# A change to a kernel

A Trainium2 kernel in Tile for eight cores. Each change is traced through the code before it is run; then its result is given, and at the end why.

## The inputs

From the reference program:

~~~python
kernel_name = 'mk_seq_postln_d1_jaxref_r4_b77ff8'
~~~

The reference program's inputs, by name, type and shape, before any split over the cores:

~~~text
L0_attn_x: bfloat16 [4, 1024, 256]
L0_attn_W_in: bfloat16 [256, 1160]
L0_attn_conv_w: bfloat16 [640, 4]
L0_attn_conv_b: bfloat16 [640]
L0_attn_dt_bias: bfloat16 [8]
L0_attn_A_log: bfloat16 [8]
L0_attn_D: bfloat16 [8]
L0_attn_norm_w: bfloat16 [512]
L0_attn_W_out: bfloat16 [512, 256]
L0_ffn_sg: bfloat16 [704, 256]
L0_ffn_su: bfloat16 [704, 256]
L0_ffn_sd: bfloat16 [256, 704]
L0_ffn_rg: bfloat16 [7, 704, 256]
L0_ffn_ru: bfloat16 [7, 704, 256]
L0_ffn_rd: bfloat16 [7, 256, 704]
L0_ffn_wr: bfloat16 [7, 256]
L0_ffn_rb: bfloat16 [7]
~~~

## The kernel

This version passes the check below. Parts that the changes do not touch are left out, as marked.

~~~python
import contextlib
import concourse.bass as bass
import concourse.tile as tile
from concourse import mybir
from concourse.dve_ops import TENSOR_MUL_SAT
from concourse.replica_groups import PhysicalAddress, get_dma_mask_from_physical, logical_to_physical_core_id
F32 = mybir.dt.float32
BF = mybir.dt.bfloat16
I32 = mybir.dt.int32
U32 = mybir.dt.uint32
ACT = mybir.ActivationFunctionType
ALU = mybir.AluOpType
GROUPS = [list(range(8))]
def input_shard_spec():
    return {}
def kernel(tc, ins, outs):
    nc = tc.nc
    V, S, G, T, SP = nc.vector, nc.scalar, nc.gpsimd, nc.tensor, nc.sync
    out = outs[0]
    x_d = ins["L0_attn_x"][:, :, :].flatten_outer_dims()
    with tc.sbuf_pool(name="glob", bufs=1) as gp, tc.psum_pool(name="ps", bufs=1) as pp, contextlib.ExitStack() as stack:
        mstack = contextlib.ExitStack()
# ... lines 23 to 25 left out
        def mm_ps(shape=(128, 512), dt=F32, name="mm"):
            return pp.tile(list(shape), dt, name=name, tag="mm", bufs=4)
        def tp_ps(shape=(128, 512), dt=BF, name="tp"):
            return pp.tile(list(shape), dt, name=name, tag="tp", bufs=2)
        def d_ps(shape=(128, 1024), dt=F32, name="dps"):
            return pp.tile(list(shape), dt, name=name, tag="d", bufs=1)
        epst = gp.tile([128, 1], F32, name="epst")
        def rsq(dst, src, scale=1.0):
            t = wp.tile([128, 1], F32, name="rsqt")
            S.activation(out=t[:], in_=src, func=ACT.Ln, bias=epst[:], scale=scale)
            S.activation(out=dst[:], in_=t[:], func=ACT.Exp, scale=-0.5)
        ET = mybir.EngineType
        stack.enter_context(contextlib.nullcontext())
        ordered = contextlib.ExitStack()
        ordered.enter_context(tc.manual_schedule(engines={ET.PE, ET.Activation, ET.DVE, ET.Pool}))
        idb = gp.tile([128, 128], BF, name="idb")
        G.memset(idb[:], 1.0)
        G.affine_select(out=idb[:], in_=idb[:], pattern=[[-1, 128]], base=0, channel_multiplier=1, compare_op=ALU.is_equal, fill=0.0)
        cbr = cp.tile([128, 640], BF, name="cbr")
        V.memset(cbr[:], 0.0)
        S.preload_act_table_set("natural_log_exp_and_others")
        pid_sp = SP.partition_id()
        cw = cp.tile([128, 5, 4], BF, name="cw")
        S.dma_start(out=cw[:], in_=ins["L0_attn_conv_w"][:, :].rearrange("(t p) k -> p t k", p=128))
        W = bp.tile([128, 2, 1160], BF, name="W")
        Win = ins["L0_attn_W_in"][:, :].rearrange("(k p) n -> p k n", p=128)
        S.dma_start(out=W[:, :, 512:1160], in_=Win[:, :, 512:1160])
        dtb8 = cp.tile([128, 8], BF, name="dtb8")
        S.dma_start(out=dtb8[:], in_=ins["L0_attn_dt_bias"][:].partition_broadcast(128))
        xt = bp.tile([128, 4, 256], BF, name="xt")
        SP.dma_start(out=xt[:], in_=x_d[bass.ds(pid_sp * 512, 512), :].rearrange("(c p) d -> p c d", p=128))
        hal = cp.tile([3, 256], BF, name="hal")
        hb = (pid_sp // 2) * 1024 + (pid_sp % 2) * 509
        SP.dma_start(out=hal[:], in_=x_d[bass.ds(hb, 3), :])
        pidi = cp.tile([128, 1], U32, name="pidi")
        SP.dma_start(out=pidi[:], in_=nc.partition_id_tensor[:, :].partition_broadcast(128))
        alog = cp.tile([128, 8], BF, name="alog")
        SP.dma_start(out=alog[:], in_=ins["L0_attn_A_log"][:].partition_broadcast(128))
        SP.dma_start(out=cbr[0:1, :], in_=ins["L0_attn_conv_b"][:].unsqueeze(0))
        D8 = cp.tile([128, 8], BF, name="D8")
        SP.dma_start(out=D8[:], in_=ins["L0_attn_D"][:].partition_broadcast(128))
        egu = [gp.tile([128, 8, 1408], BF, name=f"egu{k}") for k in range(2)]
        edn = gp.tile([128, 8, 1536], BF, name="edn")
        hall = gp.tile([128, 8, 256], BF, name="hall")
        SP.dma_start(out=W[:, :, 0:512], in_=Win[:, :, 0:512])
        nas = [bp.tile([128, 2, 1536], BF, name=f"na{i}") for i in range(3)]
# ... lines 72 to 74 left out
        shared = [ins[k] for k in ("L0_ffn_sg", "L0_ffn_su", "L0_ffn_sd")]
        def own_load(i, a, dst, part):
            if i == 2:
                SP.dma_start(out=dst.rearrange("p (k i) -> p k i", k=2)[:, :, 0:704], in_=a.rearrange("(k p) i -> p k i", p=128))
            elif part == 0:
                SP.dma_start(out=dst.rearrange("p (t h) -> p t h", t=6)[:, 0:5, :], in_=a[0:640, :].rearrange("(t p) h -> p t h", p=128))
            else:
                SP.dma_start(out=dst.rearrange("p (t h) -> p t h", t=6)[0:64, 5, :], in_=a[640:704, :])
        order = [(0, 0), (1, 0), (0, 1), (1, 1), (2, 0)]
        for i, part in order:
# ... lines 85 to 87 left out
        ga, ua = (nas[i][:, 0, :].rearrange("p (t h) -> p t h", t=6) for i in range(2))
        da = nas[2][:, 0, :].rearrange("p (k i) -> p k i", k=2)
        Wo = bp.tile([128, 4, 256], BF, name="Wo")
        SP.dma_start(out=Wo[:], in_=ins["L0_attn_W_out"][:, :].rearrange("(k p) n -> p k n", p=128))
        nw = cp.tile([128, 4], BF, name="nw")
        SP.dma_start(out=nw[:], in_=ins["L0_attn_norm_w"][:].rearrange("(k p) -> p k", p=128))
        V.memset(epst[:], 1e-5)
        mhalf = gp.tile([128, 1], F32, name="mhalf")
        V.memset(mhalf[:], -0.5)
        onesb = gp.tile([128, 128], BF, name="onesb")
        V.memset(onesb[:], 1.0)
        rb8 = gp.tile([128, 8], BF, name="rb8")
        V.memset(rb8[:], -1e30)
        SP.dma_start(out=rb8[:, 0:7], in_=ins["L0_ffn_rb"][:].partition_broadcast(128))
        wr = gp.tile([128, 256], BF, name="wr")
        V.memset(wr[:], 0.0)
        SP.dma_start(out=wr[0:7, :], in_=ins["L0_ffn_wr"][:, :])
        pio = cp.tile([128, 1], I32, name="pio")
        G.iota(pio[:], pattern=[[0, 1]], base=0, channel_multiplier=1)
        iof = gp.tile([128, 8], F32, name="iof")
        G.iota(iof[:], pattern=[[1, 8]], base=0, channel_multiplier=0, allow_small_or_imprecise_dtypes=True)
        hio3 = cp.tile([128, 8, 128], BF, name="hio")
        hio = hio3[:]
        G.iota(hio, pattern=[[1, 8], [0, 128]], base=0, channel_multiplier=0, allow_small_or_imprecise_dtypes=True)
        mgu = [gp.tile([128, 11, 128], BF, name=f"mgu{k}") for k in range(2)]
        mdn = gp.tile([128, 6, 256], BF, name="mdn")
        G.memset(mdn[64:128, 5, :], 0.0)
        idf = cp.tile([128, 128], F32, name="idf")
        G.tensor_copy(out=idf[:], in_=idb[:])
        e127 = cp.tile([128, 128], F32, name="e127")
        G.memset(e127[:], 1.0)
        G.affine_select(out=e127[:], in_=e127[:], pattern=[[0, 128]], base=-127, channel_multiplier=1, compare_op=ALU.is_equal, fill=0.0)
        maskt = cp.tile([128, 4, 128], BF, name="maskt")
        G.memset(maskt[:], 0.0)
        G.affine_select(out=maskt[:], in_=maskt[:], pattern=[[0, 4], [1, 128]], base=0, channel_multiplier=-1, compare_op=ALU.is_ge, fill=-1e38)
        pb = cp.tile([128, 7], I32, name="pb")
        sh_and = dict(op0=ALU.arith_shift_right, op1=ALU.bitwise_and)
        V.tensor_scalar(out=pb[:, 0:1], in0=pio[:], scalar1=7, scalar2=None, op0=ALU.bitwise_and)
        V.tensor_scalar(out=pb[:, 1:2], in0=pio[:], scalar1=3, scalar2=3, **sh_and)
        V.tensor_scalar(out=pb[:, 2:3], in0=pio[:], scalar1=5, scalar2=None, op0=ALU.arith_shift_right)
        V.tensor_scalar(out=pb[:, 3:4], in0=pio[:], scalar1=3, scalar2=None, op0=ALU.bitwise_and)
        V.tensor_scalar(out=pb[:, 4:5], in0=pio[:], scalar1=3, scalar2=1, **sh_and)
        V.tensor_scalar(out=pb[:, 5:6], in0=pio[:], scalar1=4, scalar2=1, **sh_and)
        V.tensor_scalar(out=pb[:, 6:7], in0=pio[:], scalar1=2, scalar2=1, **sh_and)
        pf = cp.tile([128, 7], F32, name="pf")
        V.tensor_copy(out=pf[:], in_=pb[:])
        mO, m23 = pf[:, 4:5], pf[:, 5:6]
        pinv = cp.tile([128, 2], F32, name="pinv")
        V.tensor_scalar(out=pinv[:], in0=pf[:, 4:6], scalar1=-1.0, scalar2=1.0, op0=ALU.mult, op1=ALU.add)
        mE, m01 = pinv[:, 0:1], pinv[:, 1:2]
        qs = cp.tile([128, 2], F32, name="qs")
        V.scalar_tensor_tensor(out=qs[:, 0:1], in0=pf[:, 2:3], scalar=2.0, in1=pf[:, 6:7], op0=ALU.mult, op1=ALU.add)
        V.scalar_tensor_tensor(out=qs[:, 1:2], in0=pf[:, 1:2], scalar=-100.0, in1=qs[:, 0:1], op0=ALU.mult, op1=ALU.add)
        m4 = cp.tile([128, 4], F32, name="m4")
        chm = cp.tile([128, 4], F32, name="chm")
        chA = cp.tile([128, 4], F32, name="chA")
        chB = cp.tile([128, 4], F32, name="chB")
        V.tensor_scalar(out=m4[:], in0=iof[:, 0:4], scalar1=pf[:, 3:4], scalar2=None, op0=ALU.is_equal)
        V.tensor_scalar(out=chm[:], in0=iof[:, 0:4], scalar1=pf[:, 2:3], scalar2=None, op0=ALU.is_equal)
        V.tensor_scalar(out=chA[:], in0=chm[:], scalar1=m23, scalar2=-1.0, op0=ALU.mult, op1=ALU.mult)
        V.tensor_scalar(out=chB[:], in0=chm[:], scalar1=m01, scalar2=None, op0=ALU.mult)
        d8 = cp.tile([128, 8], F32, name="d8")
        V.tensor_scalar(out=d8[:], in0=iof[:], scalar1=pf[:, 0:1], scalar2=None, op0=ALU.is_equal)
        xT = bp.tile([128, 2, 516], BF, name="xT")
        warm = mm_ps(name="warm")
        for i in range(8):
            T.matmul(warm[:].rearrange("p (a b) -> p a b", a=4), lhsT=idb[:], rhs=idb[:].unsqueeze(1).to_broadcast([128, 4, 128]), start=True, stop=True)
        cwf = cp.tile([128, 5, 4], F32, name="cwf")
        V.tensor_copy(out=cwf[:], in_=cw[:])
        dg = bp.tile([128, 5, 4, 128], BF, name="dg")
        def diag(ts, eng):
            for t in ts:
                for k in range(4):
                    if eng is S:
                        S.activation(out=dg[:, t, k, :], in_=idb[:], func=ACT.Copy, scale=cwf[:, t, k:k + 1])
                    else:
                        eng.tensor_scalar(out=dg[:, t, k, :], in0=idb[:], scalar1=cwf[:, t, k:k + 1], scalar2=None, op0=ALU.mult)
        diag((4, 0), V)
        diag((1, 2), S)
        diag((3,), G)
        Wdt = cp.tile([128, 2, 4, 8], BF, name="Wdt")
        for kt in range(2):
            V.tensor_copy(out=Wdt[:, kt], in_=W[:, kt, 1152:1160].unsqueeze(1).to_broadcast([128, 4, 8]))
        for kt in range(2):
            ps = tp_ps(name="xtp")
            for c in range(4):
                T.transpose(ps[:, c * 128:(c + 1) * 128], xt[:, c, kt * 128:(kt + 1) * 128], idb[:])
            V.tensor_copy(out=xT[:, kt, 3:515], in_=ps[:])
        pdt = mm_ps(shape=(128, 128), name="pdt")
        for c in range(4):
            for kt in range(2):
                T.matmul(pdt[32 * c:32 * c + 32, :], lhsT=Wdt[:, kt].rearrange("p r h -> p (r h)"), rhs=xT[:, kt, 3 + 128 * c:131 + 128 * c], start=(kt == 0), stop=(kt == 1))
        t8 = cp.tile([128, 8], F32, name="t8")
        dtb = cp.tile([128, 1], F32, name="dtb")
        V.tensor_tensor(out=t8[:], in0=d8[:], in1=dtb8[:], op=ALU.mult)
        V.reduce_sum(out=dtb[:], in_=t8[:], axis=mybir.AxisListType.X)
        pidh = cp.tile([128, 1], I32, name="pidh")
        half = cp.tile([128, 1], F32, name="half")
        hm = cp.tile([3, 256], BF, name="hm")
        ph = tp_ps(shape=(128, 2, 4), name="htp")
        V.tensor_scalar(out=pidh[:], in0=pidi[:].bitcast(I32), scalar1=1, scalar2=None, op0=ALU.bitwise_and)
        V.tensor_copy(out=half[:], in_=pidh[:])
        V.tensor_scalar(out=hm[:], in0=hal[:], scalar1=half[0:3, :], scalar2=None, op0=ALU.mult)
        def ct(name, dt=F32):
            return cp.tile([128, 128], dt, name=name)
        Xc = bp.tile([128, 5, 516], BF, name="Xc")
        def inproj_ch(t):
            px = mm_ps(name="pxc")
            for kt in range(2):
                T.matmul(px[:], lhsT=W[:, kt, 512 + 128 * t:640 + 128 * t], rhs=xT[:, kt, 3:515], start=(kt == 0), stop=(kt == 1))
            if t not in (2, 3):
                S.activation(out=Xc[:, t, 3:515], in_=px[:], func=ACT.Copy)
            return px
        av = ct("av")
        S.activation(out=av[:], in_=pdt[:], func=ACT.Abs, bias=dtb[:])
        vp = ct("vp")
        V.tensor_scalar(out=vp[:], in0=pdt[:], scalar1=dtb[:], scalar2=0.0, op0=ALU.add, op1=ALU.max)
        ee = ct("ee")
        S.activation(out=ee[:], in_=av[:], func=ACT.Exp, scale=-1.0)
        lnw = ct("lnw")
        S.activation(out=lnw[:], in_=ee[:], func=ACT.Ln, bias=1.0)
        t8b = cp.tile([128, 8], F32, name="t8b")
        alg = cp.tile([128, 1], F32, name="alg")
        V.tensor_tensor(out=t8b[:], in0=d8[:], in1=alog[:], op=ALU.mult)
        V.reduce_sum(out=alg[:], in_=t8b[:], axis=mybir.AxisListType.X)
        eA = cp.tile([128, 1], F32, name="eA")
        S.activation(out=eA[:], in_=alg[:], func=ACT.Exp)
        inproj_ch(4)
        inproj_ch(0)
        for kt in range(2):
            T.transpose(ph[:, kt, 0:3], hm[:, kt * 128:(kt + 1) * 128], idb[0:3, 0:3])
        V.tensor_copy(out=xT[:, :, 0:3], in_=ph[:, :, 0:3])
        inproj_ch(1)
        phx = tp_ps(shape=(128, 5, 4), dt=F32, name="phx")
        for t in range(5):
            for kt in range(2):
                T.matmul(phx[:, t, 0:3], lhsT=W[:, kt, 512 + 128 * t:640 + 128 * t], rhs=xT[:, kt, 0:3], start=(kt == 0), stop=(kt == 1))
        pxc2 = inproj_ch(2)
        pxc3 = inproj_ch(3)
        ue = ct("ue")
        V.tensor_scalar(out=ue[:], in0=ee[:], scalar1=-0.5, scalar2=1.0, op0=ALU.mult, op1=ALU.add)
        V.tensor_mul(out=ue[:], in0=ue[:], in1=ee[:])
        V.tensor_max(out=ue[:], in0=ue[:], in1=lnw[:])
        dt = ct("dt")
        V.tensor_add(out=dt[:], in0=ue[:], in1=vp[:])
        cum = ct("cum")
        V.tensor_tensor_scan(out=cum[:], data0=dt[:], data1=vp[:], initial=0.0, op0=ALU.add, op1=ALU.max)
        negA = cp.tile([128, 1], F32, name="negA")
        V.tensor_scalar(out=negA[:], in0=eA[:], scalar1=-1.0, scalar2=None, op0=ALU.mult)
        cend = cp.tile([128, 1], F32, name="cend")
        V.tensor_scalar(out=cend[:], in0=cum[:, 127:128], scalar1=negA[:], scalar2=None, op0=ALU.mult)
        ec = ct("ec")
        S.activation(out=ec[:], in_=cum[:], func=ACT.Exp, scale=negA[:])
        dec = ct("dec")
        S.activation(out=dec[:], in_=cum[:], func=ACT.Exp, scale=eA[:], bias=cend[:])
        S.preload_act_table_set("silu_and_others")
        V.tensor_copy(out=Xc[:, :, 0:3], in_=phx[:, :, 0:3])
        V.tensor_copy(out=Xc[:, 2, 3:515], in_=pxc2[:])
        V.tensor_copy(out=Xc[:, 3, 3:515], in_=pxc3[:])
        rm = cp.tile([128, 4], F32, name="rm")
        V.tensor_scalar(out=rm[:], in0=iof[:, 0:4], scalar1=pf[:, 1:2], scalar2=None, op0=ALU.is_equal)
        t4 = ct("t4")
        V.tensor_scalar(out=t4[:], in0=dt[:], scalar1=rm[:, 1:2], scalar2=None, op0=ALU.mult)
        V.scalar_tensor_tensor(out=t4[:], in0=ec[:], scalar=rm[:, 0:1], in1=t4[:], op0=ALU.mult, op1=ALU.add)
        V.tensor_mul(out=dec[:], in0=dec[:], in1=dt[:])
        V.scalar_tensor_tensor(out=t4[:], in0=dec[:], scalar=rm[:, 2:3], in1=t4[:], op0=ALU.mult, op1=ALU.add)
        tm = cp.tile([128, 4, 4, 8], F32, name="tm")
        cd = cp.tile([128, 4, 4], F32, name="cd")
        cpd = cp.tile([128, 4, 4], F32, name="cpd")
        def wtrans(dst, blocks, eng):
            ps = mm_ps(shape=(128, 1024), dt=BF, name="wtp")
            off = 0
            np_ = 128
            for (a, n) in blocks:
                kk, mp = a.shape[0], a.shape[1]
                np_ = min(np_, mp)
                T.transpose(ps[0:mp, off:off + n], a, idb[0:kk, 0:kk])
                off += n
            if eng is S:
                S.activation(out=dst, in_=ps[0:np_, 0:off], func=ACT.Copy)
            else:
                V.tensor_copy(out=dst, in_=ps[0:np_, 0:off])
        def wtrans_gu(kt, e0, e1):
            hs = slice(kt * 128, kt * 128 + 128)
            wtrans(mgu[kt][:, 0:8, :].rearrange("p a b -> p (a b)"), [(w[:, j, hs], 128) for j in range(4) for w in (ga, ua)], e0)
            wtrans(mgu[kt][:, 8:11, :].rearrange("p a b -> p (a b)"), [(w[:, 4, hs], 128) for w in (ga, ua)] + [(w[0:64, 5, hs], 64) for w in (ga, ua)], e1)
        def wtrans_dn():
            wtrans(mdn[:, 0:4, :].rearrange("p a b -> p (a b)"), [(da[:, k, i * 128:(i + 1) * 128], 128) for i in range(4) for k in (0, 1)], S)
            wtrans(mdn[:, 4, :], [(da[:, k, 512:640], 128) for k in (0, 1)], V)
            wtrans(mdn[0:64, 5, :], [(da[:, k, 640:704], 128) for k in (0, 1)], V)
        zs = bp.tile([128, 4, 512], BF, name="zs")
        xs = bp.tile([128, 4, 512], BF, name="xs")
        pc4 = bp.tile([128, 4, 4, 128], BF, name="pc4")
        bcs, cT, gsb, bT = pc4[:, 0], pc4[:, 1], pc4[:, 2], pc4[0:64, 3]
        xdt = bp.tile([128, 4, 512], BF, name="xdt")
        xw = bp.tile([128, 4, 512], BF, name="xw")
        hl = bp.tile([128, 4, 256], F32, name="hl")
        hbuf = bp.tile([128, 256], BF, name="hbuf")
        cTs = bp.tile([128, 4, 4, 128], BF, name="cTs")
        Mt = bp.tile([128, 4, 8, 128], BF, name="Mt")
        Ms = [Mt[:, c] for c in range(4)]
        def conv(c, mid=None):
            pbc = tp_ps(shape=(128, 128), dt=F32, name="pbc")
            T.matmul(pbc[:], lhsT=onesb[:], rhs=cbr[:, 512:640], start=True, stop=False)
            for k in range(4):
                T.matmul(pbc[:], lhsT=Xc[:, 4, 128 * c + k:128 * c + k + 128], rhs=dg[:, 4, k, :], start=False, stop=(k == 3))
            px = mm_ps(name="px")
            T.matmul(px[:], lhsT=onesb[:], rhs=cbr[:, 0:512], start=True, stop=False, skip_group_check=True)
            for t in range(4):
                if t == 2 and mid:
                    mid()
                for k in range(4):
                    T.matmul(px[:, 128 * t:128 * t + 128], lhsT=Xc[:, t, 128 * c + k:128 * c + k + 128], rhs=dg[:, t, k, :], start=False, stop=(k == 3), skip_group_check=True)
            S.activation(out=bcs[:, c, :], in_=pbc[:], func=ACT.Silu)
            S.activation(out=xs[:, c, :], in_=px[:], func=ACT.Silu)
        def zproj(c):
            pz = mm_ps(name="pz")
            for kt in range(2):
                T.matmul(pz[:], lhsT=xT[:, kt, 3 + 128 * c:131 + 128 * c], rhs=W[:, kt, 0:512], start=(kt == 0), stop=(kt == 1))
            S.activation(out=zs[:, c, :], in_=pz[:], func=ACT.Silu)
        def decay(c):
            halves = [d_ps()] if c % 2 == 0 else [mm_ps(name="dm0"), mm_ps(name="dm1")]
            for hh in range(2):
                o = halves[0][:, hh * 512:hh * 512 + 512] if c % 2 == 0 else halves[hh][:]
                T.matmul(o, lhsT=lhc[:, c, :], rhs=rhD[:, 4 * hh:4 * hh + 4, :].rearrange("p a b -> p (a b)"), start=True, stop=False)
                T.matmul(o, lhsT=idb[:], rhs=maskt[:].rearrange("p a b -> p (a b)"), start=False, stop=True)
            for i, t in enumerate(halves):
                w = 1024 // len(halves)
                S.activation(out=Ms[c].rearrange("p h t -> p (h t)")[:, i * w:(i + 1) * w], in_=t[:], func=ACT.Exp)
        def mulM(c):
            V.tensor_tensor(out=Ms[c], in0=Ms[c], in1=gsb[:, c, :].unsqueeze(1).to_broadcast([128, 8, 128]), op=ALU.mult)
        def post1(c):
            pb_ = tp_ps(shape=(128, 128), name="bctp")
            T.transpose(pb_[:], bcs[:, c, :], idb[:])
            V.tensor_copy(out=bT[:, c, :], in_=pb_[0:64, :])
            V.tensor_copy(out=cT[0:64, c, :], in_=pb_[64:128, :])
            V.tensor_copy(out=cT[64:128, c, :], in_=pb_[64:128, :])
        def state(c):
            pst = mm_ps(shape=(128, 256), name="pst")
            T.matmul(pst[0:64, :], lhsT=bcs[:, c, 0:64], rhs=xw[:, c, 0:256], start=True, stop=True)
            T.matmul(pst[64:128, :], lhsT=bcs[:, c, 0:64], rhs=xw[:, c, 256:512], start=True, stop=True)
            if c == 0:
                V.tensor_copy(out=hl[:, 1, :], in_=pst[:])
            else:
                hv = wp.tile([128, 256], F32, name="hv")
                V.tensor_tensor(out=hv[:].rearrange("p (h d) -> p h d", h=4), in0=hl[:, c, :].rearrange("p (h d) -> p h d", h=4), in1=cd[:, c, :].unsqueeze(2).to_broadcast([128, 4, 64]), op=ALU.mult)
                V.tensor_tensor(out=(hl[:, c + 1, :] if c < 3 else hbuf[:]), in0=hv[:], in1=pst[:], op=ALU.add)
        def scores(c):
            pg = tp_ps(shape=(128, 128), dt=F32, name="pg")
            T.matmul(pg[:], lhsT=bT[:, c, :], rhs=cT[0:64, c, :], start=True, stop=True)
            V.tensor_copy(out=gsb[:, c, :], in_=pg[:])
        def scaled_c(c):
            pe_ = mm_ps(name="pec")
            T.matmul(pe_[:], lhsT=selE[:, 2 * c:2 * c + 2, :].rearrange("p a b -> p (a b)"), rhs=ecd[:].rearrange("p a b -> p (a b)"), start=True, stop=True)
            V.tensor_tensor(out=cTs[:, c], in0=pe_[:].rearrange("p (h t) -> p h t", h=4), in1=cT[:, c, :].unsqueeze(1).to_broadcast([128, 4, 128]), op=ALU.mult)
        def xwt(c):
            G.tensor_tensor(out=xw[:, c, :].rearrange("p (h d) -> p h d", h=8), in0=xs[:, c, :].rearrange("p (h d) -> p h d", h=8), in1=tm[:, c, 2, :].unsqueeze(2).to_broadcast([128, 8, 64]), op=ALU.mult)
        hcs = xT[:].rearrange("p k n -> p (k n)")[:, 0:1024].rearrange("p (c n) -> p c n", c=4)
        def hstart(c):
            if c == 0:
                V.tensor_scalar(out=hcs[:, 0, :], in0=hall[:, bass.ds((pid_v // 2) * 2, 1), :].squeeze(1), scalar1=half[:], scalar2=None, op0=ALU.mult)
                return
            hv2 = wp.tile([128, 256], F32, name="hv")
            eng = V if c == 1 else G
            eng.tensor_tensor(out=hv2[:].rearrange("p (h d) -> p h d", h=4), in0=hcs[:, 0, :].rearrange("p (h d) -> p h d", h=4), in1=cpd[:, c, :].unsqueeze(2).to_broadcast([128, 4, 64]), op=ALU.mult)
            eng.tensor_tensor(out=hcs[:, c, :], in0=hv2[:], in1=hl[:, c, :], op=ALU.add)
        def wt1():
            wtrans_gu(1, S, S)
            return cc.remote_dma_broadcast_einops(egu[1][:], mgu[1][:].rearrange("p a b -> p (a b)"), remote_sem=cc.sems[1], **bc)
        def wt2():
            return cc.remote_dma_broadcast_einops(edn[:], mdn[:].rearrange("p a b -> p (a b)"), remote_sem=cc.sems[2], **bc)
        ecd = cp.tile([128, 4, 128], BF, name="ecd")
        selE = cp.tile([128, 8, 64], BF, name="selE")
        delta = cp.tile([128, 8, 128], BF, name="delta")
        rhD = delta
        lhc = cp.tile([128, 4, 128], BF, name="lhc")
        hi, lo, pc, vr = (ct(n, BF) for n in ("hi", "lo", "pc", "vr"))
        dd_ = cp.tile([128, 8, 128], BF, name="ddiag")
        nwf = cp.tile([128, 4], F32, name="nwf")
# ... lines 367 to 372 left out
        def xdtt(c):
            G.tensor_tensor(out=xdt[:, c, :].rearrange("p (h d) -> p h d", h=8), in0=xs[:, c, :].rearrange("p (h d) -> p h d", h=8), in1=tm[:, c, 1, :].unsqueeze(2).to_broadcast([128, 8, 64]), op=ALU.mult)
        def tmT():
            ptm = mm_ps(shape=(128, 128), name="ptm")
            T.transpose(ptm[:], t4[:], idf[:])
            V.tensor_copy(out=tm[:].rearrange("p c r h -> p (c r h)"), in_=ptm[:])
# ... lines 379 to 381 left out
        V.tensor_scalar(out=hi[:], in0=cum[:], scalar1=negA[:], scalar2=None, op0=ALU.mult)
        V.scalar_tensor_tensor(out=lo[:], in0=cum[:], scalar=negA[:], in1=hi[:], op0=ALU.mult, op1=ALU.subtract)
        V.tensor_scalar(out=pc[:], in0=hi[:], scalar1=mE, scalar2=None, op0=ALU.mult)
        V.scalar_tensor_tensor(out=pc[:], in0=lo[:], scalar=mO, in1=pc[:], op0=ALU.mult, op1=ALU.add)
        V.tensor_scalar(out=vr[:], in0=pc[:], scalar1=m01, scalar2=m23, op0=ALU.mult, op1=ALU.add)
        V.tensor_tensor(out=rhD[:], in0=delta[:], in1=vr[:].unsqueeze(1).to_broadcast([128, 8, 128]), op=ALU.mult)
        xwt(1)
        for h in range(4):
            S.activation(out=ecd[:, h, :], in_=ec[:], func=ACT.Copy, scale=m4[:, h:h + 1])
        conv(2)
        pcd = mm_ps(shape=(128, 32), name="pcd")
        T.matmul(pcd[:].rearrange("p (c h) -> p c h", c=4), lhsT=e127[:], rhs=tm[:, :, 0, :], start=True, stop=True)
        pcd3 = pcd[:].rearrange("p (c h) -> p c h", c=4)
        V.tensor_copy(out=cd[0:64], in_=pcd3[0:64, :, 0:4])
        V.tensor_copy(out=cd[64:128], in_=pcd3[64:128, :, 4:8])
# ... lines 397 to 399 left out
        V.tensor_copy(out=cpd[:, 1, :], in_=cd[:, 0, :])
        V.tensor_mul(out=cpd[:, 2, :], in0=cpd[:, 1, :], in1=cd[:, 1, :])
        V.tensor_mul(out=cpd[:, 3, :], in0=cpd[:, 2, :], in1=cd[:, 2, :])
        V.tensor_scalar(out=selE[:], in0=hio[:, :, 0:64], scalar1=qs[:, 1:2], scalar2=None, op0=ALU.is_equal)
# ... lines 404 to 426 left out
        tri = gp.tile([128, 128], BF, name="tri")
        G.memset(tri[:], 1.0)
        G.affine_select(out=tri[:], in_=tri[:], pattern=[[1, 128]], base=0, channel_multiplier=-1, compare_op=ALU.is_gt, fill=0.0)
        z8 = gp.tile([128, 8], F32, name="z8")
        G.memset(z8[:], 0.0)
        io16 = gp.tile([128, 1024], mybir.dt.float16, name="io16")
        G.iota(io16[:], pattern=[[1, 1024]], base=0, channel_multiplier=0, allow_small_or_imprecise_dtypes=True)
        decay(0)
        scores(0)
# ... lines 436 to 454 left out
        x1f = gp.tile([128, 4, 256], F32, name="x1f")
        x1b = gp.tile([128, 4, 256], BF, name="x1b")
        x1l = W[:].rearrange("p k n -> p (k n)")[:, 1024:2048].rearrange("p (c n) -> p c n", c=4)
        x1T = gp.tile([128, 2, 512], BF, name="x1T")
# ... lines 459 to 463 left out
        def y_a(c):
            pt = None
            if c % 2 == 1:
                pt = d_ps(shape=(128, 2, 512), name="py")
                ptv = [pt[:, hh, 0:256] for hh in range(2)]
            else:
                ptv = [mm_ps(shape=(128, 256), name=f"pyh{hh}")[:] for hh in range(2)]
            for hh in range(2):
                for n, (l, r) in enumerate(((dd_, xs), (Ms[c], xdt))):
                    for h4 in range(4):
                        h = 4 * hh + h4
                        T.matmul(ptv[hh][:, h4 * 64:h4 * 64 + 64], lhsT=l[:, h, :], rhs=r[:, c, h * 64:h * 64 + 64], start=(n == 0 and h4 == 0), stop=False, skip_group_check=True)
            for h4 in range(4):
                for hh in range(2):
                    T.matmul(ptv[hh][:, h4 * 64:h4 * 64 + 64], lhsT=cTs[64 * hh:64 * hh + 64, c, h4, :], rhs=hcs[64 * hh:64 * hh + 64, c, h4 * 64:h4 * 64 + 64], start=False, stop=True, skip_group_check=True)
            pys[c] = (pt, ptv)
        def y_z(c):
            pt, ptv = pys[c]
            yz = yzs[c] = wp.tile([128, 512], BF, name="yz")
            if c % 2 == 1:
                V.tensor_tensor(out=yz[:].rearrange("p (a b) -> p a b", a=2), in0=pt[:, :, 0:256], in1=zs[:, c, :].rearrange("p (a b) -> p a b", a=2), op=ALU.mult)
            else:
                for hh in range(2):
                    V.tensor_tensor(out=yz[:, hh * 256:hh * 256 + 256], in0=ptv[hh], in1=zs[:, c, hh * 256:hh * 256 + 256], op=ALU.mult)
        def y_b(c):
            yz = yzs[c]
            ss = wp.tile([128, 1], F32, name="ss")
            sq = wp.tile([128, 512], BF, name="sq", bufs=1)
            pyt = tp_ps(shape=(128, 4, 128), name="pyt")
            for k in range(4):
                T.transpose(pyt[:, k, :], yz[:, k * 128:(k + 1) * 128], idb[:])
            yT = yTs[c] = wp.tile([128, 4, 128], BF, name="yT")
            S.activation(out=sq[:], in_=yz[:], func=ACT.Square, scale=512.0 ** -0.5, accum_out=ss[:])
            S.activation(out=yT[:], in_=pyt[:], func=ACT.Copy)
            rss[c] = wp.tile([128, 1], F32, name="rs")
            t = wp.tile([128, 1], F32, name="rst")
            G.tensor_scalar(out=t[:], in0=ss[:], scalar1=1e-5, scalar2=None, op0=ALU.add)
            G.tensor_tensor(out=rss[c][:], in0=t[:], in1=mhalf[:], op=ALU.pow)
        def y_c(c):
            po = mm_ps(shape=(128, 256), name="po")
            for k in range(4):
                T.matmul(po[:], lhsT=yTs[c][:, k, :], rhs=Wos[:, k, :], start=(k == 0), stop=(k == 3))
            r1 = x1f[:, c, :]
            V.scalar_tensor_tensor(out=r1, in0=po[:], scalar=rss[c][:], in1=xt[:, c, :], op0=ALU.mult, op1=ALU.add)
            bs = wp.tile([128, 6], F32, name="bs", bufs=4)
            V.bn_stats(out=bs[:], in_=r1)
            mv = wp.tile([128, 2], F32, name="mv", bufs=4)
            V.bn_aggr(out=mv[:], in_=bs[:])
            rstd = wp.tile([128, 1], F32, name="rstd", bufs=4)
            return r1, mv, rstd
        def y_r(r1, mv, rstd):
            rsq(rstd, mv[:, 1:2])
        def y_d(c, r1, mv, rstd):
            V.tensor_scalar(out=x1f[:, c, :], in0=r1, scalar1=mv[:, 0:1], scalar2=rstd[:], op0=ALU.subtract, op1=ALU.mult)
            eng = G if c < 3 else V
            eng.tensor_copy(out=x1b[:, c, :], in_=x1f[:, c, :])
            eng.tensor_tensor(out=x1l[:, c, :], in0=x1f[:, c, :], in1=x1b[:, c, :], op=ALU.subtract)
        def y_e(c):
            ps = tp_ps(shape=(128, 4, 128), name="x1tp")
            for n, src in enumerate((x1b, x1l)):
                for kt in range(2):
                    T.transpose(ps[:, 2 * n + kt, :], src[:, c, kt * 128:(kt + 1) * 128], idb[:])
            for n, dst in enumerate((x1T, x1lT)):
                if c < 3:
                    S.activation(out=dst[:, :, c * 128:(c + 1) * 128], in_=ps[:, 2 * n:2 * n + 2, :], func=ACT.Copy)
                else:
                    V.tensor_copy(out=dst[:, :, c * 128:(c + 1) * 128], in_=ps[:, 2 * n:2 * n + 2, :])
        wrT = gp.tile([128, 2, 8], BF, name="wrT")
        def wr_t():
            ps = tp_ps(shape=(128, 2, 128), name="wrtp")
            for kt in range(2):
                T.transpose(ps[:, kt, :], wr[:, kt * 128:(kt + 1) * 128], idb[:])
            V.tensor_copy(out=wrT[:], in_=ps[:, :, 0:8])
        lg = gp.tile([128, 4, 8], F32, name="lg")
        mx = gp.tile([128, 4, 8], F32, name="mx")
        mi = gp.tile([128, 4, 8], U32, name="mi")
        def top2(c):
            pl = tp_ps(shape=(128, 8), dt=F32, name="pl")
            for n, src in enumerate((x1T, x1lT)):
                for kt in range(2):
                    T.matmul(pl[:], lhsT=src[:, kt, c * 128:(c + 1) * 128], rhs=wrT[:, kt, :], start=(n == 0 and kt == 0), stop=(n == 1 and kt == 1))
            V.tensor_tensor(out=lg[:, c, :], in0=pl[:], in1=rb8[:], op=ALU.add)
            V.max(out=mx[:, c, :], in_=lg[:, c, :])
            V.max_index(out=mi[:, c, :], in_max=mx[:, c, :], in_values=lg[:, c, :])
        def fill(n):
            wf = mm_ps(name="fill")
            for _ in range(n):
                T.matmul(wf[:].rearrange("p (a b) -> p a b", a=4), lhsT=idb[:], rhs=idb[:].unsqueeze(1).to_broadcast([128, 4, 128]), start=True, stop=True)
        y_a(0)
        mulM(2)
        y_z(0)
        y_a(1)
        y_z(1)
        y_b(0)
        y_a(2)
        mulM(3)
        y_z(2)
        y_b(1)
        ln0 = y_c(0)
        y_a(3)
        y_z(3)
        y_b(2)
        y_r(*ln0)
        ln1 = y_c(1)
        y_b(3)
        y_d(0, *ln0)
        ln2 = y_c(2)
        y_r(*ln1)
        wtrans_dn()
        ln3 = y_c(3)
        y_r(*ln2)
        y_d(1, *ln1)
        wr_t()
        n1 = wt2()
        y_d(2, *ln2)
        y_r(*ln3)
        y_e(0)
        fill(3)
        y_d(3, *ln3)
        y_e(1)
        fill(2)
        y_e(2)
        S.preload_act_table_set("silu_and_others")
        top2(0)
        y_e(3)
        top2(1)
        top2(3)
        top2(2)
        mstack.close()
        ep = stack.enter_context(tc.sbuf_pool(name="moe", bufs=1))
        wp = stack.enter_context(tc.sbuf_pool(name="work2", bufs=2))
        cc.wait_inc(cc.sems[0], n0, acquire=[egu[0][:]])
        cc.wait_inc(cc.sems[1], n4, acquire=[egu[1][:]])
        hTe = [ep.tile([128, 6, 512], BF, name=f"hTe{i}") for i in range(2)]
        for i in range(2):
            G.memset(hTe[i][64:128, 5, :], 0.0)
        ys = [[ep.tile([128, 512], BF, name=f"ys{i}{kt}") for kt in range(2)] for i in range(2)]
        for i in range(2):
            for kt in range(2):
                G.memset(ys[i][kt][:], 0.0)
        oall = ep.tile([128, 8, 1024], BF, name="oall")
        G.memset(oall[:].rearrange("p a b -> p (a b)").bitcast(F32), 0.0)
        cc.wait_inc(cc.sems[2], n1, acquire=[edn[:]])
        cstack.close()
        cc = stack.enter_context(tc.collective(replica_groups=GROUPS, shared_outs=[oall[:]], sems=4))
        so_ = cc.sems
        cc.wait_entry_barrier(synchronizes=[oall[:]])
        gu = [[egu[k][:, e, :].rearrange("p (a b) -> p a b", a=11) for k in range(2)] for e in range(8)]
        dn = [edn[:, e, :].rearrange("p (a b) -> p a b", a=6) for e in range(8)]
        hT = ep.tile([128, 6, 512], BF, name="hT")
        wg = gu[7]
        Xe = ep.tile([128, 7, 2, 512], BF, name="Xe")
        Pes = {}
        def shared_gu(j):
            pgt = mm_ps(name="pgt")
            for kt in range(2):
                T.matmul(pgt[:], lhsT=wg[kt][:, 2 * j, :], rhs=x1T[:, kt, :], start=(kt == 0), stop=(kt == 1))
            sg = wp.tile([128, 512], BF, name="sgs")
            if j < 5:
                put = mm_ps(name="put")
                for kt in range(2):
                    T.matmul(put[:], lhsT=wg[kt][:, 2 * j + 1, :], rhs=x1T[:, kt, :], start=(kt == 0), stop=(kt == 1))
                S.activation(out=sg[:], in_=pgt[:], func=ACT.Silu)
                return lambda: V.tensor_tensor(out=hT[:, j, :], in0=sg[:], in1=put[:], op=ALU.mult)
            S.activation(out=sg[0:64, :], in_=pgt[0:64, :], func=ACT.Silu)
            return lambda: V.tensor_tensor(out=hT[0:64, 5, :], in0=sg[0:64, :], in1=pgt[64:128, :], op=ALU.mult)
        def counts(e):
            eng_ = V
            r = nc.values_load(cI[0:1, e:e + 1], engines=[ET.PE, ET.Activation, ET.DVE] + ([ET.Pool] if eng_ is G else []), min_val=1, max_val=512, skip_runtime_bounds_check_because="a token count of 512 rows, floored at one")
            for eng in (T, S, V) + ((G,) if eng_ is G else ()):
                eng.move_shape([eng.shape_register(e)], [[(1, r)]])
            Pe = Pes[e] = wp.tile([128, 4, 512], BF, name="Pe", bufs=3)
            rv = eng_.shape_register(e)
            for c in range(4):
                eng_.tensor_scalar(out=Pe[:, c, :].shape_from_register(rv), in0=io16[:, 0:512].shape_from_register(rv), scalar1=rke[:, c, e:e + 1], scalar2=None, op0=ALU.is_equal)
        def gather(e, kts=(0, 1)):
            Pe, rt, rs_ = Pes[e], T.shape_register(e), S.shape_register(e)
            for kt in kts:
                px = tp_ps(dt=F32, name="px")
                for c in range(4):
                    T.matmul(px[:].shape_from_register(rt), lhsT=x1b[:, c, kt * 128:(kt + 1) * 128], rhs=Pe[:, c, :].shape_from_register(rt), start=(c == 0), stop=(c == 3))
                S.activation(out=Xe[:, e, kt, :].shape_from_register(rs_), in_=px[:].shape_from_register(rs_), func=ACT.Copy)
        B48 = [128, 4, 8]
        mif = ep.tile([128, 4, 2], F32, name="mif")
        V.tensor_copy(out=mif[:], in_=mi[:, :, 0:2])
        ohs = []
        for k in range(2):
            oh = ep.tile([128, 4, 8], F32, name=f"oh{k}")
            V.tensor_tensor(out=oh[:], in0=iof[:].unsqueeze(1).to_broadcast(B48), in1=mif[:, :, k:k + 1].to_broadcast(B48), op=ALU.is_equal)
            ohs.append(oh)
        mb = ep.tile([128, 4, 8], BF, name="mb")
        V.tensor_tensor(out=mb[:], in0=ohs[0][:], in1=ohs[1][:], op=ALU.add)
        h0 = shared_gu(0)
        pr = tp_ps(shape=(128, 5, 8), dt=F32, name="pr")
        for c in range(5):
            srcs = [(onesb, k) for k in range(min(c, 4))] + ([(tri, c)] if c < 4 else [])
            for n, (l, k) in enumerate(srcs):
                T.matmul(pr[:, c, :], lhsT=l[:], rhs=mb[:, k, :], start=(n == 0), stop=(n == len(srcs) - 1))
        rk = ep.tile([128, 5, 8], F32, name="rk")
        V.tensor_copy(out=rk[:], in_=pr[:])
        cI = ep.tile([1, 8], I32, name="cI")
        cO = ep.tile([1, 8], I32, name="cO")
        V.tensor_scalar(out=cI[:], in0=rk[0:1, 4, :], scalar1=1.0, scalar2=None, op0=ALU.max)
        rke = ep.tile([128, 4, 8], F32, name="rke")
        V.scalar_tensor_tensor(out=rke[:], in0=rk[:, 0:4, :], scalar=1.0, in1=mb[:], op0=ALU.add, op1=ALU.mult)
        V.tensor_scalar(out=rke[:], in0=rke[:], scalar1=-1.0, scalar2=None, op0=ALU.add)
# ... lines 670 to 673 left out
        incl = ep.tile([128, 8], F32, name="incl")
        V.tensor_tensor_scan(out=incl[:], data0=rk[:, 4, :], data1=z8[:], initial=0.0, op0=ALU.add, op1=ALU.add)
        offs = ep.tile([128, 8], F32, name="offs")
        V.tensor_tensor(out=offs[:], in0=incl[:], in1=rk[:, 4, :], op=ALU.subtract)
        V.tensor_copy(out=cO[:], in_=offs[0:1, :])
# ... lines 679 to 684 left out
        st = ep.tile([128, 4, 8], F32, name="st")
        th = ep.tile([128, 4], F32, name="th")
        sk = [ep.tile([128, 4, 8], F32, name=f"sk{k}") for k in range(2)]
        slot = [ep.tile([128, 4], F32, name=f"slot{k}") for k in range(2)]
        wk2 = [ep.tile([128, 4], F32, name=f"wk{k}") for k in range(2)]
        Pk = [ep.tile([128, 4, 1024], BF, name=f"P{k}") for k in range(2)]
        PT = ep.tile([128, 8, 512], BF, name="PT")
        def slots():
            V.tensor_tensor(out=st[:], in0=rk[:, 0:4, :], in1=offs[:].unsqueeze(1).to_broadcast(B48), op=ALU.add)
            V.tensor_tensor(out=th[:].unsqueeze(2), in0=mx[:, :, 0:1], in1=mx[:, :, 1:2], op=ALU.subtract)
            S.activation(out=th[:], in_=th[:], func=ACT.Tanh, scale=0.5)
            for k in range(2):
                V.tensor_tensor(out=sk[k][:], in0=st[:], in1=ohs[k][:], op=ALU.mult)
                V.reduce_sum(out=slot[k][:], in_=sk[k][:], axis=mybir.AxisListType.X)
                V.tensor_scalar(out=wk2[k][:], in0=th[:], scalar1=(0.5, -0.5)[k], scalar2=0.5, op0=ALU.mult, op1=ALU.add)
        def onehots(c):
            for k in range(2):
                V.tensor_scalar(out=Pk[k][:, c, :], in0=io16[:], scalar1=slot[k][:, c:c + 1], scalar2=wk2[k][:, c:c + 1], op0=ALU.is_equal, op1=ALU.mult)
            G.tensor_tensor(out=Pk[0][:, c, :], in0=Pk[0][:, c, :], in1=Pk[1][:, c, :], op=ALU.add)
        def combine(c):
            ps = tp_ps(shape=(128, 8, 128), name="ptp")
            for sl in range(8):
                T.transpose(ps[:, sl, :], Pk[0][:, c, sl * 128:sl * 128 + 128], idb[:])
            if c % 2:
                S.activation(out=PT[:, :, c * 128:(c + 1) * 128], in_=ps[:], func=ACT.Copy)
            else:
                V.tensor_copy(out=PT[:, :, c * 128:(c + 1) * 128], in_=ps[:])
        SW = 1536
        YT = [ep.tile([128, SW], BF, name=f"YT{kt}") for kt in range(2)]
        oreg = {}
        def pair(i):
            if i % 3 == 0:
                t = d_ps(name="bgu")
                return t[:, 0:512], t[:, 512:1024]
            return mm_ps(name="bg")[:], mm_ps(name="bu")[:]
        def gate_up(e, j):
            rt, rs_, rv = T.shape_register(e), S.shape_register(e), V.shape_register(e)
# ... lines 722 to 725 left out
            if j < 5:
                for kt in range(2):
                    T.matmul(bu.shape_from_register(rt), lhsT=gu[e][kt][:, 2 * j + 1, :], rhs=Xe[:, e, kt, :].shape_from_register(rt), start=(kt == 0), stop=(kt == 1))
                up, rows = bu, slice(0, 128)
            else:
                up, rows = bg[64:128, :], slice(0, 64)
            sg = wp.tile([128, 512], BF, name="sgd", bufs=3)
            S.activation(out=sg[rows, :].shape_from_register(rs_), in_=bg[rows, :].shape_from_register(rs_), func=ACT.Silu)
            V.custom_op(TENSOR_MUL_SAT, out=h[rows, j, :].shape_from_register(rv), in0=sg[rows, :].shape_from_register(rv), in1=up.shape_from_register(rv), s0=3.0e38, s1=-3.0e38)
        def down(e, kt, eng):
            rt = T.shape_register(e)
            h = hTe[e % 2]
            if kt == 0:
                oreg[e] = nc.values_load(cO[0:1, e:e + 1], engines=[ET.DVE if e > 4 else ET.Pool], min_val=0, max_val=1024, skip_runtime_bounds_check_because="a running sum of 1024 slots")
            yd = tp_ps(dt=F32, name="yd")
            for j in range(6):
                T.matmul(yd[:].shape_from_register(rt), lhsT=dn[e][:, j, kt * 128:(kt + 1) * 128], rhs=h[:, j, :].shape_from_register(rt), start=(j == 0), stop=(j == 5))
            if e == 6:
                return yd
            copy_y(e, kt, eng, yd)
        def place_y(e, kt):
            (V if e > 4 else G).tensor_copy(out=YT[kt][:, bass.ds(oreg[e], 512)], in_=ys[e % 2][kt][:])
        def copy_y(e, kt, eng, yd, place=True):
            rs_, rv = S.shape_register(e), V.shape_register(e)
            yt = ys[e % 2][kt]
            if eng is S:
                S.activation(out=yt[:].shape_from_register(rs_), in_=yd[:].shape_from_register(rs_), func=ACT.Copy)
            else:
                V.tensor_copy(out=yt[:].shape_from_register(rv), in_=yd[:].shape_from_register(rv))
            if place:
                place_y(e, kt)
        Ys = ep.tile([128, 8, 256], BF, name="Ys")
        accs = [None] * 4
        def shared_down(c):
            accs[c] = mm_ps(shape=(128, 256), name="acc")
            for j in range(6):
                kk = 128 if j < 5 else 64
                T.matmul(accs[c][:], lhsT=hT[0:kk, j, c * 128:(c + 1) * 128], rhs=dn[7][0:kk, j, :], start=(j == 0), stop=False)
        def part(c, half):
            for sl in range(4 * half, 4 * half + 4):
                T.matmul(accs[c][:], lhsT=PT[:, sl, c * 128:(c + 1) * 128], rhs=Ys[:, sl, :], start=False, stop=(sl == 7))
        def unslot(half, engs, later=False):
            if half == 0:
                dd = d_ps(shape=(128, 2, 2, 2, 256), dt=BF, name="ytp")
                pss = [dd[:, 0, 0], dd[:, 1, 0]]
            else:
                pss = [d_ps(shape=(128, 2, 256), dt=BF, name="ytp1")[:], tp_ps(shape=(128, 2, 256), dt=BF, name="ytp2")[:]]
            for q in range(2):
                for s2 in range(2):
# ... lines 775 to 777 left out
            def copies():
                for q, eng in enumerate(engs):
                    o = Ys[:, 4 * half + 2 * q:4 * half + 2 * q + 2, :]
                    if eng is S:
                        S.activation(out=o, in_=pss[q], func=ACT.Copy)
                    else:
                        V.tensor_copy(out=o, in_=pss[q])
            if later:
                return copies
            copies()
        slots()
# ... lines 789 to 807 left out
        shared_down(0)
        ucopy = unslot(0, (V, V), True)
        yd0 = down(6, 0, S)
        yd1 = down(6, 1, V)
        copy_y(6, 0, S, yd0, False)
        copy_y(6, 1, V, yd1, False)
        S.preload_act_table_set("natural_log_exp_and_others")
        place_y(6, 0)
# ... lines 816 to 819 left out
        part(0, 0)
        def to_rank0(slots_, src, sem, dst):
            for arm in tc.SwitchCoreId([ET.Pool, ET.SP], n=128):
                rank = arm.logical % 8
                phys = [logical_to_physical_core_id(arm.logical - rank + r) for r in range(8)]
                masks = [get_dma_mask_from_physical(p, phys[0]) for p in phys]
                if rank:
                    pa = PhysicalAddress.from_phys(phys[0])
                    cc.remote_dma(slots_[:, rank, :], src, remote_sem=sem, pid=pa.pnc, routing_id=pa.rid, dma_engine_mask=masks[rank])
                else:
                    cc.wait_inc(sem, sum(bin(m).count("1") for m in masks[1:]), acquire=[slots_])
                    SP.dma_start(out=dst, in_=slots_)
        ov = oall[:].rearrange("p r f -> p (r f)").rearrange("p (c r d) -> p c r d", c=4, r=8)
        def scatter(c):
# ... lines 834 to 839 left out
            r2 = wp.tile([128, 256], F32, name="r2")
            V.tensor_tensor(out=r2[:], in0=acc[:], in1=x1f[:, c, :], op=ALU.add)
            bs = wp.tile([128, 6], F32, name="bs")
            V.bn_stats(out=bs[:], in_=r2[:])
            mv = wp.tile([128, 2], F32, name="mv")
            V.bn_aggr(out=mv[:], in_=bs[:])
            rstd = wp.tile([128, 1], F32, name="rstd")
            rsq(rstd, mv[:, 1:2])
            return r2, mv, rstd
        def finish(c, r2, mv, rstd):
            V.tensor_scalar(out=ov[:, c, 0], in0=r2[:], scalar1=mv[:, 0:1], scalar2=rstd[:], op0=ALU.subtract, op1=ALU.mult)
            dst = out[:, :, :].flatten_outer_dims().rearrange("(r c p) d -> c p r d", r=8, p=128)[c]
            to_rank0(ov[:, c], ov[:, c, 0], so_[c], dst)
# ... lines 853 to 860 left out
~~~

## The check

Each version is built for the chip and then run in the instruction-level simulator with its race detector on. The run must end, and the outputs must be finite and agree with the reference within bounds. A version can fail by a data race, a semaphore race, a deadlock, NaN or inf, wrong values, a read of memory that it has not written, or a refusal by the build. The simulator fills memory that was never written with NaN and refuses most reads of bytes that still belong to an earlier tile. Tile gives a tile its slot at its first write; tiles of one tag take their slots in the order in which the code first writes them, while other ready work may be reordered; a deadlock over slots is found when the kernel is built. The race detector takes semaphore waits and drains, with what follows from them, as order. Queue order serves between TensorE's matmuls and transposes, except in the row-tile case below; on another engine it does not order a compute instruction's write after an earlier compute instruction's read, whatever the distance. It also counts as data races, when nothing orders them, two engines on one PSUM bank and 32-partition quadrant, reads included; two matmuls from different row tiles of one tiling mode into one bank and quadrant; and two Pool instructions in which different Q7 cores both read or both write the same 16 partitions, the cores being counted from each operand's start partition. A wait on an engine's compute instruction covers its earlier compute instructions. Most reads of SBUF or PSUM bytes last written under another tensor's name are refused, padding included.

## Change 1, to the kernel above

~~~diff
--- before.py
+++ after.py
@@ -254,7 +254,7 @@
         tm = cp.tile([128, 4, 4, 8], F32, name="tm")
         cd = cp.tile([128, 4, 4], F32, name="cd")
         cpd = cp.tile([128, 4, 4], F32, name="cpd")
-        def wtrans(dst, blocks, eng):
+        def wtrans(dst, blocks, eng, later=False):
             ps = mm_ps(shape=(128, 1024), dt=BF, name="wtp")
             off = 0
             np_ = 128
@@ -263,10 +263,14 @@
                 np_ = min(np_, mp)
                 T.transpose(ps[0:mp, off:off + n], a, idb[0:kk, 0:kk])
                 off += n
-            if eng is S:
-                S.activation(out=dst, in_=ps[0:np_, 0:off], func=ACT.Copy)
-            else:
-                V.tensor_copy(out=dst, in_=ps[0:np_, 0:off])
+            def copy():
+                if eng is S:
+                    S.activation(out=dst, in_=ps[0:np_, 0:off], func=ACT.Copy)
+                else:
+                    V.tensor_copy(out=dst, in_=ps[0:np_, 0:off])
+            if later:
+                return copy
+            copy()
         def wtrans_gu(kt, e0, e1):
             hs = slice(kt * 128, kt * 128 + 128)
             wtrans(mgu[kt][:, 0:8, :].rearrange("p a b -> p (a b)"), [(w[:, j, hs], 128) for j in range(4) for w in (ga, ua)], e0)
@@ -274,7 +278,7 @@
         def wtrans_dn():
             wtrans(mdn[:, 0:4, :].rearrange("p a b -> p (a b)"), [(da[:, k, i * 128:(i + 1) * 128], 128) for i in range(4) for k in (0, 1)], S)
             wtrans(mdn[:, 4, :], [(da[:, k, 512:640], 128) for k in (0, 1)], V)
-            wtrans(mdn[0:64, 5, :], [(da[:, k, 640:704], 128) for k in (0, 1)], V)
+            return wtrans(mdn[0:64, 5, :], [(da[:, k, 640:704], 128) for k in (0, 1)], V, True)
         zs = bp.tile([128, 4, 512], BF, name="zs")
         xs = bp.tile([128, 4, 512], BF, name="xs")
         pc4 = bp.tile([128, 4, 4, 128], BF, name="pc4")
@@ -505,6 +509,8 @@
                 T.matmul(po[:], lhsT=yTs[c][:, k, :], rhs=Wos[:, k, :], start=(k == 0), stop=(k == 3))
             r1 = x1f[:, c, :]
             V.scalar_tensor_tensor(out=r1, in0=po[:], scalar=rss[c][:], in1=xt[:, c, :], op0=ALU.mult, op1=ALU.add)
+            if c == 3:
+                y_d(2, *ln2)
             bs = wp.tile([128, 6], F32, name="bs", bufs=4)
             V.bn_stats(out=bs[:], in_=r1)
             mv = wp.tile([128, 2], F32, name="mv", bufs=4)
@@ -524,7 +530,7 @@
                 for kt in range(2):
                     T.transpose(ps[:, 2 * n + kt, :], src[:, c, kt * 128:(kt + 1) * 128], idb[:])
             for n, dst in enumerate((x1T, x1lT)):
-                if c < 3:
+                if c < 2:
                     S.activation(out=dst[:, :, c * 128:(c + 1) * 128], in_=ps[:, 2 * n:2 * n + 2, :], func=ACT.Copy)
                 else:
                     V.tensor_copy(out=dst[:, :, c * 128:(c + 1) * 128], in_=ps[:, 2 * n:2 * n + 2, :])
@@ -538,7 +544,7 @@
         mx = gp.tile([128, 4, 8], F32, name="mx")
         mi = gp.tile([128, 4, 8], U32, name="mi")
         def top2(c):
-            pl = tp_ps(shape=(128, 8), dt=F32, name="pl")
+            pl = mm_ps(shape=(128, 8), name="pl")
             for n, src in enumerate((x1T, x1lT)):
                 for kt in range(2):
                     T.matmul(pl[:], lhsT=src[:, kt, c * 128:(c + 1) * 128], rhs=wrT[:, kt, :], start=(n == 0 and kt == 0), stop=(n == 1 and kt == 1))
@@ -546,7 +552,7 @@
             V.max(out=mx[:, c, :], in_=lg[:, c, :])
             V.max_index(out=mi[:, c, :], in_max=mx[:, c, :], in_values=lg[:, c, :])
         def fill(n):
-            wf = mm_ps(name="fill")
+            wf = d_ps(shape=(128, 512), name="fill")
             for _ in range(n):
                 T.matmul(wf[:].rearrange("p (a b) -> p a b", a=4), lhsT=idb[:], rhs=idb[:].unsqueeze(1).to_broadcast([128, 4, 128]), start=True, stop=True)
         y_a(0)
@@ -569,26 +575,27 @@
         y_d(0, *ln0)
         ln2 = y_c(2)
         y_r(*ln1)
-        wtrans_dn()
+        y_d(1, *ln1)
+        y_r(*ln2)
         ln3 = y_c(3)
-        y_r(*ln2)
-        y_d(1, *ln1)
+        mid = wtrans_dn()
         wr_t()
-        n1 = wt2()
-        y_d(2, *ln2)
+        y_e(0)
         y_r(*ln3)
-        y_e(0)
+        mid()
         fill(3)
-        y_d(3, *ln3)
         y_e(1)
         fill(2)
+        y_d(3, *ln3)
         y_e(2)
+        top2(0)
         S.preload_act_table_set("silu_and_others")
-        top2(0)
         y_e(3)
+        n1 = wt2()
+        fill(2)
         top2(1)
+        top2(2)
         top2(3)
-        top2(2)
         mstack.close()
         ep = stack.enter_context(tc.sbuf_pool(name="moe", bufs=1))
         wp = stack.enter_context(tc.sbuf_pool(name="work2", bufs=2))
~~~

### Trace

1. Hunks in order.
- `wtrans` gains `later`; the evacuation becomes a closure `copy` over `ps`, `dst`, `off`, `np_`, `eng` (tag "mm").
- `wtrans_dn` returns the third copy undone (`mdn[0:64, 5, :]`).
- `y_c(3)` calls `y_d(2, *ln2)` between its PSUM read and `bn_stats`.
- `y_e(2)` evacuates on VectorE instead of ScalarE.
- `pl` moves from tag "tp" (2 slots) to "mm" (4 slots).
- `fill` moves from "mm" to "d" (1 slot, two banks).
- The closing sequence is reordered: `wt2` goes after `y_e(3)`, `mid()` after `y_r(*ln3)`, a third fill call is added, and `top2` runs 0, 1, 2, 3.

2. The closure. In the third `wtrans` call each `a` is `da[:, k, 640:704]`, shape [128, 64], so `mp` = 64, `np_` = 64, and `off` runs 0, 128, 256. Could a later call change the captured values? Each call has its own cells, so `mid()` reads `ps[0:64, 0:256]`. That is what the two transposes wrote, at bytes 0–255 and 256–511 of one bank. The destination has 64 partitions and 256 columns. `wtrans_gu` and the first two `wtrans_dn` calls leave `later=False` and run `copy()` at once. Shapes agree.

3. Python names. `y_c` now uses `y_d` and `ln2`, both locals of `kernel` captured as cells. `y_d` is defined before the first `y_c` call. The branch runs only for c = 3, and `ln2 = y_c(2)` has run by then. No unbound name arises.

4. Data for `y_d(2)` inside `y_c(3)`. It needs mv2 and rstd2. `y_c(2)` writes mv2 through `bn_aggr`; `y_r(*ln2)` writes rstd2 and is now traced before `ln3 = y_c(3)`. The old code called `y_r(*ln2)` after `y_c(3)`, so this move is needed and is present. `y_d(2)` touches `x1f[:, 2, :]`, while `y_c(3)` has just written `x1f[:, 3, :]` and next reads it. The row sets are disjoint. `bs`, `mv` and `rstd` have `bufs=4` for four calls, so nothing is recycled. The standalone `y_d(2, *ln2)` is removed, so row 2 is not normalised twice.

5. The other `y_d` and `y_r` calls. `y_d(1, *ln1)` follows `y_r(*ln1)`. `y_d(3, *ln3)` follows `y_r(*ln3)`, with fills and `y_e(1)` between. Every `y_e(c)` follows its `y_d(c)`: 0 long before, 1 before `y_c(3)`, 2 inside it, 3 just before `y_e(2)`. So x1b and x1l exist before their transposes.

6. Tag "mm" by hand, in first-write order: pyh0, pyh1 (c = 2), po0, po1, po2, po3, wtp1, wtp2, wtp3, pl0, pl1, pl2, pl3. With four slots, each tile is sure of one once the fourth-previous one and those before it are released.
- po3 needs pyh1, read in `y_z(2)`.
- wtp1 needs po0, wtp2 needs po1, wtp3 needs po2: all read by VectorE in earlier `y_c` calls.
- pl0 needs po3, read in `y_c(3)`.
- pl1 needs wtp1 (ScalarE copy), pl2 needs wtp2 (VectorE copy), pl3 needs wtp3, read by `mid()`.

Does the late `mid()` close a cycle? `mid()` stands in VectorE's order before `y_d(3)` and waits only for the wtp3 transposes, which precede `wr_t` on TensorE. No mm tile is first written between wtp3 and `mid()`, since `fill` has left the tag. The slots close.

7. Tag "tp": wrtp, x1tp0, x1tp1, x1tp2, x1tp3.
- x1tp1 needs wrtp, copied by VectorE before `mid()`.
- x1tp2 needs x1tp0, copied by ScalarE.
- x1tp3 needs x1tp1, copied by ScalarE.

ScalarE order is `y_r(ln2)`, the wtp1 copy, two x1tp0 copies, `y_r(ln3)`, two x1tp1 copies, preload. `y_r(ln3)` waits for mv3, which VectorE makes in `y_c(3)`; VectorE there waits for po3 and for rstd2, which ScalarE made earlier. No loop.

8. Tag "d". The last earlier owner is py of `y_a(3)`, read in `y_z(3)`, long before `fill(3)`. `fill` writes [128, 512] fp32, 2048 bytes, one bank of the two-bank slot, and nothing reads it. Successive fill tiles are only TensorE writes in queue order with full-array operands. The next owners are later `d_ps` tiles. Bank total stays 4 + 2 + 2 = 8.

9. VectorE order at the end: `mid` copy, `y_d(3)`, two x1tp2 copies, top2(0), two x1tp3 copies, top2(1), top2(2), top2(3). TensorE order: y_e(1), fill, y_e(2), top2(0), y_e(3), fill, top2(1..3). x1tp2 waits on Pool's x1l for c = 2; Pool waits on VectorE's `tensor_scalar` in `y_d(2)`. top2(0) reads chunk 0 of x1T and x1lT and `wrT`, all earlier. The cross-engine orders are consistent.

10. PSUM accumulation for `pl`. Could old contents of an mm bank, or its `has_written` bits, leak in? The first of four matmuls has `start=True`; the Trainium skill's PSUM page states that such a matmul clears the bits of the whole bank on the quadrants written and overwrites. VectorE reads exactly the eight written columns. Closed.

11. `wt2` now. It reads all of `mdn`. Writers are the memset of `mdn[64:128, 5, :]`, the ScalarE copy of blocks 0–3, the VectorE copy of block 4 and `mid()` for rows 0–63 of block 5. All are traced before `n1 = wt2()`, so the tracked dependence covers them; had `wt2` stayed put it would have preceded `mid()`. `n1` is assigned before `cc.wait_inc(cc.sems[2], n1, ...)`, and sems[2] keeps its one use here. The definition of `bc` is left out. The printed wait follows the send on every core, so no core waits on `sems[2]` before sending this one.

12. Operand rules and tables. `y_e(2)` on VectorE takes one PSUM input and writes bf16 to SBUF, legal. The silu preload follows the last Ln/Exp in `y_r(ln3)`. The owner of `x1lT` is left out; its writes keep that name and precede the `top2` reads. Pool gets no PSUM operand: `y_d(2)` keeps Pool on x1f, x1b and x1l, partition for partition.

13. Weighing. No fault was found. The riskiest access is the deferred read of wtp3, with `wt2` depending on it; `mid()` before `fill(3)` closes both the slot and the missing rows of `mdn`. Next is the early `y_d(2)`, closed by `y_r(*ln2)` before `ln3 = y_c(3)`. What remains open lies in omitted lines, chiefly `bc` and `x1lT`. The forecast is a pass.

Verdict before the run: it passes the check (chance of passing: 88 in 100).

### Result

The version passed the check.

## Why change 1 passed

A near version read memory that it had not written, or went out of bounds:

~~~text
concourse.bass_interp.WorkerFailure: Worker process crashed during simulation: 1 (exit code 1), 2 (exit code 1), 3 (exit code 1), 4 (exit code 1), 5 (exit code 1), 6 (exit code 1), 7 (exit code 1), 8 (exit code 1)
Worker 1 raised RuntimeError: Attempt to read data for sbuf tensor rstd_905 (id: 144) accessed memory that's uninitialized
(The other workers' errors are in this exception's `raised`, and on stderr.)
~~~

From that version to this one:

~~~diff
--- before.py
+++ after.py
@@ -577,6 +577,6 @@
         y_r(*ln1)
         y_d(1, *ln1)
+        y_r(*ln2)
         ln3 = y_c(3)
-        y_r(*ln2)
         mid = wtrans_dn()
         wr_t()
~~~

The riskiest spot is the early `y_d(2, *ln2)` inside `y_c(3)`. Its `tensor_scalar` runs on VectorE and reads `mv[:, 0:1]` and `rstd[:]` of chunk 2. `y_c` only creates `rstd`; the single writer is `rsq`, called through `y_r`. The read is therefore sound only if `y_r(*ln2)` is issued before `ln3 = y_c(3)`.

The near version differs in that one hunk: `y_r(*ln2)` stood after `ln3 = y_c(3)`. There `y_d(2)` read a tile with no earlier writer, and Worker 1 reported `rstd_905` as uninitialized. The message names the tensor but not the chunk; it is chunk 2's, since the diff moves only that call and every other printed `rstd` is written before it is read.

The rule comes from the code and the message: Tile takes dependences from accesses in code order, so a write issued later cannot feed an earlier read, and the simulator refuses the read. With the write first, VectorE is made to wait for ScalarE's `Exp`.

In the original kernel the standalone `y_d(2, *ln2)` came well after `y_r(*ln2)`, which protected the read. The other deferral, `mid()`, is closed by preceding both `pl` in tag "mm" and `wt2()`.

The trace in hindsight. The forecast was right. Step 4 decided it: it found that `y_d(2)` needs chunk 2's `rstd`, that only `y_r(*ln2)` writes it, and that the move ahead of `ln3 = y_c(3)` is needed. The near version's message bears that out. One reason in step 6 is false, though its conclusion holds: no `mm` tile is first written between wtp3 and `mid()` because every `fill` call comes after `mid()`, not because `fill` left the tag.

The slot recount holds: pl3 needs wtp3, four tiles earlier in tag "mm", and the tags take 4 + 2 + 2 = 8 banks. The pass settles the doubts over the late `mid()`, the moved `wt2()` and the unprinted `bc` and `x1lT` for the simulator; a chip was not run. Steps 11 and 12 rested partly on those left-out definitions.

To carry over. When a consumer is moved into a helper that runs earlier, list each small tile it reads and check that every writer is issued before that helper call; here the `rstd` writer had to move with `y_d`.
